# A change to a kernel

A Trainium2 kernel in raw Bass. Each change is traced through the code before it is run; then its result is given, and at the end why.

## The inputs

The reference program's inputs, by name, type and shape:

~~~text
x: float32 [8, 256, 128]
cond_256: float32 [8, 32]
L0_cond_rms_w: float32 [128]
L0_cond_wg_W: float32 [128, 8]
L0_cond_wg_b: float32 [8]
L0_cond_gg_W: float32 [32, 8]
L0_cond_gg_b: float32 [8]
L0_cond_W1: float32 [8, 128, 256]
L0_cond_b1: float32 [8, 256]
L0_cond_W2: float32 [8, 256, 256]
L0_cond_b2: float32 [8, 256]
L0_cond_W3: float32 [8, 256, 128]
L0_cond_b3: float32 [8, 128]
L1_cond_q_right: float32 [4, 32]
L1_cond_spectral_gate: float32 [1, 1, 1, 32]
~~~

## The kernel

This version passes the check below. Parts that the changes do not touch are left out, as marked.

~~~python
from contextlib import ExitStack
import concourse.bass as bass
from concourse import mybir
F32 = mybir.dt.float32
F16 = mybir.dt.float16
I32 = mybir.dt.int32
ALU = mybir.AluOpType
ACT = mybir.ActivationFunctionType
X_AXIS = mybir.AxisListType.X
P = 128
BATCH, SEQ, H = 8, 256, 128
TOKENS = BATCH * SEQ
COLS = TOKENS // P
E, M, G = 8, 256, 32
TOP_K = 2
PAIRS = TOP_K * COLS
MC = M // P
UNROLL = 6
NOW = 3
NUM_TILES = (TOP_K * TOKENS + E * (P - 1)) // P
TABLE = NUM_TILES + 1
QUAT = 4
# ... lines 23 to 31 stand in the diff
               (7, 2, 2, 2, True, 1), (14, 1, 1, 1, True, 1), (11, 2, 2, 1, True, -1), (6, 1, 1, 3, True, -1)]
RIGHT_PIECES = [(0, 4, 4, 0, True, 1), (1, 1, 3, 1, True, -1), (5, 5, 3, 0, False, 1),
                (7, 2, 2, 2, True, -1), (14, 1, 1, 1, True, -1), (11, 2, 2, 1, True, 1), (6, 1, 1, 3, True, 1)]
B1_AT = 0
W1_AT = B1_AT + MC
B2_AT = W1_AT + M
W2_AT = B2_AT + MC
EARLY_COLS = W2_AT + MC * M
W3_AT, B3_AT = 0, MC * H
LATE_COLS = B3_AT + H
EXPERT_COLS = EARLY_COLS + LATE_COLS
FIRST_STEADY = UNROLL - 2
LAST_STEP = NUM_TILES
# ... lines 45 to 53 stand in the diff
    engine.wait_ge(semaphore, count)
def moe_rotation(nc, x, cond, rms_w, wg_w, wg_b, gg_w, gg_b, w1, b1, w2, b2, w3, b3,
                 q_right, gate, out):
    y_rows = nc.dram_tensor("y_rows", (TOP_K * TOKENS + TABLE * P, H), F32, kind="Internal").ap()
    with ExitStack() as ctx:
        def sb(name, shape, dt=F32):
            return ctx.enter_context(nc.sbuf_tensor(name, shape, dt))
        def ps(name, shape):
            return ctx.enter_context(nc.psum_tensor(name, shape, F32))
        def sem(name):
            return ctx.enter_context(nc.semaphore(name))
        x_sb = sb("x_sb", [P, COLS, H])
        w3_sb = sb("w3_sb", [P, E * MC, H])
        b12_sb = sb("b12_sb", [2 * E * MC, P])
        b3_sb = sb("b3_sb", [E, H])
        rms_sb = sb("rms_sb", [H, 1])
        wg_sb = sb("wg_sb", [H, E])
        gate_b_sb = sb("gate_b_sb", [1, 2, E])
        gg_sb = sb("gg_sb", [G, E])
        cond_t = sb("cond_t", [G, BATCH])
        qr_t = sb("qr_t", [QD, QUAT])
        gate_t = sb("gate_t", [QD, 1])
        ident = sb("ident", [P, P])
        before = sb("before", [P, P], F16)
        ones16 = sb("ones16", [P, P], F16)
        ones_row = sb("ones_row", [1, P])
        lane_i = sb("lane_i", [P, P], I32)
        lane16 = sb("lane16", [P, P], F16)
# ... lines 82 to 89 stand in the diff
        spare = sb("spare", [P, TABLE])
        tiles_i = sb("tiles_i", [1, ROWS * UNROLL], I32)
        tiles_f = sb("tiles_f", [1, ROWS * UNROLL])
        zeros_e = sb("zeros_e", [P, E])
        x_sq = sb("x_sq", [P, COLS, H])
        x_t = sb("x_t", [H, COLS, P])
        wg_rms = sb("wg_rms", [H, E])
        cond_rep = sb("cond_rep", [G, BATCH, COLS])
        var = sb("var", [P, COLS])
        rms = sb("rms", [P, COLS])
        rstd = sb("rstd", [P, COLS])
# ... lines 101 to 106 stand in the diff
        expv = sb("expv", [P, COLS, E])
        row_sum = sb("row_sum", [P, COLS])
        weight = sb("weight", [P, TOP_K, COLS])
        key = sb("key", [P, COLS, E])
        key_max = sb("key_max", [P, COLS])
        chosen = sb("chosen", [P, TOP_K, COLS, E])
# ... lines 113 to 122 stand in the diff
        lane_of_i = sb("lane_of_i", [P, PAIRS], I32)
        tile_of_i = sb("tile_of_i", [P, PAIRS], I32)
        lane_hot = sb("lane_hot", [P, PAIRS, P], F16)
        tile_is = sb("tile_is", [P, PAIRS, TABLE], F16)
        tile_hot = sb("tile_hot", [P, PAIRS, TABLE], F16)
# ... lines 128 to 140 left out
        q_norm = sb("q_norm", [QD, 2])
        q_root = sb("q_root", [QD, 2])
        q_inv = sb("q_inv", [QD, 2])
        gate_inv = sb("gate_inv", [QD, 1])
        left = sb("left", [QD, QUAT * QUAT])
        right_t = sb("right_t", [QD, QUAT * QUAT])
        lr_prod = sb("lr_prod", [QD, QUAT, QUAT, QUAT])
        lr_sum = sb("lr_sum", [QD, QUAT, QUAT])
        coef = sb("coef", [QD, QUAT, QUAT])
        rot0 = sb("rot0", [H, H])
        rot = sb("rot", [H, H])
# ... lines 152 to 158 stand in the diff
        x_g = sb("x_g", [P, UNROLL, H])
        x_gt = sb("x_gt", [H, P])
        h1_t = sb("h1_t", [P, 2, MC, P])
# ... lines 162 to 169 stand in the diff
        s_router_in, s_quat_in = sem("router_weights_loaded"), sem("quaternions_loaded")
        s_bias_in, s_b3_in = sem("gate_biases_loaded"), sem("b3_loaded")
        s_w12, s_w3, s_b12 = sem("w1_w2_loaded"), sem("w3_loaded"), sem("b1_b2_loaded")
        s_b12tp, s_b12t = sem("b1_b2_transposed"), sem("b1_b2_placed")
        s_const = sem("constants_made")
        s_pool = sem("pool_steps")
        s_signed = sem("quaternion_signs_placed")
        s_sq = sem("x_squared")
        s_tr = sem("x_transposed")
        s_xt = sem("x_t_copied")
        s_wgr = sem("wg_rms_made")
        s_bias = sem("gate_bias_done")
        s_logit = sem("logits_done")
# ... lines 183 to 189 stand in the diff
        s_inv = sem("slots_inverted")
        s_tables, s_row = sem("tables_made"), sem("tile_rows_made")
        s_rot = sem("rotation_made")
# ... lines 193 to 199 stand in the diff
        s_l1, s_h1t = sem("layer1_done"), sem("h1_ready")
# ... lines 201 to 224 stand in the diff
            sp.dma_start(b3_sb[:, :], b3).then_inc(s_b3_in, 16)
            for layer, b in enumerate((b1, b2)):
                sp.dma_start(b12_sb[layer * E * MC:(layer + 1) * E * MC, :],
                             b.rearrange("e (c p) -> (e c) p", p=P)).then_inc(s_b12, 16)
            sp.dma_start(w3_sb[:, :, :], w3.rearrange("e (c p) h -> p (e c) h", p=P)).then_inc(s_w3, 16)
            sp.dma_start(experts[:, :, W1_AT:W1_AT + M], w1.rearrange("e h m -> h e m")).then_inc(s_w12, 16)
            for c in range(MC):
                at = W2_AT + c * M
                sp.dma_start(experts[:, :, at:at + M],
                             w2[:, c * P:(c + 1) * P, :].rearrange("e p m -> p e m")).then_inc(s_w12, 16)
# ... lines 235 to 247 stand in the diff
            pool.wait_ge(s_pool, 1)
            pool.affine_select(out=ident[:, :], in_=ident[:, :], compare_op=ALU.not_equal, fill=1.0,
                               base=0, pattern=[[-1, P]], channel_multiplier=1).then_inc(s_const, 1)
            pool.wait_ge(s_quat_in, 16 * 3)
            for table, q, pieces in ((left, cond_t, LEFT_PIECES), (right_t, qr_t, RIGHT_PIECES)):
                for first, stride, count, component, moves, sign in pieces:
# ... lines 254 to 257 left out
            last.then_inc(s_signed, 1)
# ... lines 259 to 261 left out
            pool.memset(ones_row[:, :], 1.0).then_inc(s_const, 1)
            pool.wait_ge(s_pool, 2)
            pool.tensor_copy(rev_e[:, :], rev_e_i[:, :]).then_inc(s_const, 1)
            pool.affine_select(out=before[:, :], in_=before[:, :], compare_op=ALU.is_ge, fill=0.0,
                               base=-1, pattern=[[1, P]], channel_multiplier=-1)
            pool.memset(ones16[:, :], 1.0)
            pool.memset(minus16[:, :], -1.0)
# ... lines 269 to 283 stand in the diff
            for k in range(TOP_K):
                pairs = slice(k * COLS, (k + 1) * COLS)
                pool.wait_ge(s_tile_is, k + 1)
                pool.tensor_tensor(tile_hot[:, pairs, :], tile_is[:, pairs, :],
                                   token1[:, :].unsqueeze(2).to_broadcast([P, COLS, TABLE]),
                                   ALU.mult).then_inc(s_tile_hot, 1)
# ... lines 290 to 302 left out
            for t in range(NUM_TILES + GATHERS_AHEAD):
# ... lines 304 to 306 left out
                    pool.wait_ge(s_tables, 3)
                if t >= GATHERS_AHEAD:
# ... lines 309 to 340 stand in the diff
            act.wait_ge(s_b12tp, 1)
            for layer, at in enumerate((B1_AT, B2_AT)):
                act.activation(experts[:, :, at:at + MC],
                               bank[0][:, layer * E * MC:(layer + 1) * E * MC].rearrange("p (e c) -> p e c", c=MC),
                               ACT.Copy).then_inc(s_b12t, 1)
            act.wait_ge(s_b3tp, 1)
            act.activation(b3_t[:, :], bank[1][:, 0:E], ACT.Copy).then_inc(s_b3t, 1)
# ... lines 348 to 361 stand in the diff
                    last = act.activation(h1_t[:, u % 2, c, :], bank[1 + u % 2][:, c * P:(c + 1) * P], ACT.Relu,
                                          bias=early_now[:, u % NOW, B1_AT + c:B1_AT + c + 1])
                last.then_inc(s_h1t, 1)
            def copy_tile_t(t, u):
                act.wait_ge(s_t0, t + 1)
                act.activation(x_gt[:, :], bank[0][:, 0:P], ACT.Copy).then_inc(s_xgt, 1)
            def relu2(t, u):
                for c in range(MC):
                    act.wait_ge(s_l2, t * MC + (c + 1))
                    act.activation(h2_t[:, c, :], bank[3 + c][:, 0:P], ACT.Relu,
                                   bias=early_now[:, u % NOW, B2_AT + c:B2_AT + c + 1]).then_inc(s_h2t, 1)
# ... lines 373 to 382 stand in the diff
                for u in range(FIRST_STEADY, FIRST_STEADY + UNROLL):
# ... lines 384 to 479 stand in the diff
            dve.tensor_scalar(lane_of_i[:, :], slot_i[:, :], P - 1, None, ALU.bitwise_and).then_inc(s_slot, 1)
            dve.wait_ge(s_slot, 2)
            for k in range(TOP_K):
                pairs = slice(k * COLS, (k + 1) * COLS)
                dve.tensor_tensor(tile_is[:, pairs, :],
                                  lane16[:, 0:TABLE].unsqueeze(1).to_broadcast([P, COLS, TABLE]),
                                  tile_of_i[:, pairs].unsqueeze(2).to_broadcast([P, COLS, TABLE]),
                                  ALU.is_equal).then_inc(s_tile_is, 1)
            for n in range(HOT_PARTS):
                pairs = slice(n * PAIRS // HOT_PARTS, (n + 1) * PAIRS // HOT_PARTS)
                shape = [P, PAIRS // HOT_PARTS, P]
                dve.tensor_tensor(lane_hot[:, pairs, :], lane16[:, :].unsqueeze(1).to_broadcast(shape),
# ... lines 492 to 498 stand in the diff
            dve.wait_ge(s_inv, 1)
            step(dve.tensor_copy(second[:, :], bank[3][:, 0:TABLE]))
            step(dve.tensor_tensor(filled[:, :], bank[2][:, 0:TABLE], second[:, :], ALU.add))
            dve.tensor_scalar(gather_row[:, :], filled[:, :], -1.0, 0.0, ALU.add, ALU.max).then_inc(s_tables, 1)
            dve.tensor_scalar(is_second[:, :], second[:, :], 0.0, float(TOKENS), ALU.is_gt, ALU.mult)
            step(dve.scalar_tensor_tensor(out=is_unused[:, :], in0=filled[:, :], scalar=0.0, in1=spare[:, :],
                                          op0=ALU.is_equal, op1=ALU.mult))
            dve.tensor_tensor(row_1[:, :], filled[:, :], is_second[:, :], ALU.add).then_inc(s_tables, 1)
# ... lines 507 to 518 stand in the diff
                                experts_flat[:, bass.ds(expert_col, EARLY_COLS)]).then_inc(s_early, 1)
            def bias3(t, u, lap):
                dve.wait_ge(s_l3, t + 1)
                wait_count(dve, s_late, t + 1)
                wait_count(dve, s_scatter[u % UNROLL], 16 * lap)
# ... lines 524 to 529 stand in the diff
            def step_tiles(i, u, lap, expert_col):
                if live(i + 2):
                    fetch_early(i + 2, u + 2, expert_col)
                if live(i - 1):
                    bias3(i - 1, u - 1, lap)
                if live(i + 2):
                    fetch_late(i + 2, u + 2, expert_col)
# ... lines 537 to 544 stand in the diff
                return dve.snap(register, min_val=0, max_val=(E - 1) * EXPERT_COLS)
            dve.reg_load(now, tile_col[0:1, 0:UNROLL])
# ... lines 547 to 552 stand in the diff
                for k in range(UNROLL):
# ... lines 554 to 557 left out
                for k in range(UNROLL):
# ... lines 559 to 577 stand in the diff
                pe.wait_ge(s_x[g], 16)
                wait_count(pe, s_xt, g - 1)
                for j in range(CPC):
                    last = pe.transpose(bank[g % 2][:, j * P:(j + 1) * P], x_sb[:, g * CPC + j, :], ident[:, :])
                last.then_inc(s_tr, 1)
            def gate_logits(g):
                pe.wait_ge(s_xt, g + 1)
                for c in range(g * CPC, (g + 1) * CPC):
# ... lines 586 to 594 stand in the diff
            gate_logits(0)
# ... lines 596 to 599 left out
            gate_logits(3).then_inc(s_logit, 1)
            pe.wait_ge(s_bias_in, 16 * 3)
            pe.wait_ge(s_const, 2)
            pe.matmul(bank[3][:, 0:E], cond_rep[:, :, :].rearrange("g b c -> g (b c)"), gg_sb[:, :],
# ... lines 604 to 659 stand in the diff
            def layer1(t, u):
                pe.wait_ge(s_early, t + 1)
                pe.wait_ge(s_xgt, t + 1)
                for m in range(MC):
                    at = W1_AT + m * P
                    last = pe.matmul(bank[1 + u % 2][:, m * P:(m + 1) * P], early_now[:, u % NOW, at:at + P], x_gt[:, :],
                                     start=True, stop=True)
                last.then_inc(s_l1, 1)
            def layer2(t, u):
                pe.wait_ge(s_h1t, t + 1)
                for m in range(MC):
# ... lines 671 to 674 left out
                    last.then_inc(s_l2, 1)
            def layer3(t, u):
                pe.wait_ge(s_late, t + 1)
                wait_count(pe, s_y, t - 1)
                for c in range(MC):
                    pe.wait_ge(s_h2t, t * MC + (c + 1))
                    at = W3_AT + c * H
                    last = pe.matmul(bank[5 + u % 2][:, 0:H], h2_t[:, c, :], late_now[:, u % UNROLL, at:at + H],
                                     start=c == 0, stop=c == MC - 1)
                last.then_inc(s_l3, 1)
            def step(i, u, lap):
                if live(i + 1):
# ... lines 687 to 696 stand in the diff
                for u in range(FIRST_STEADY, FIRST_STEADY + UNROLL):
# ... lines 698 to 703 stand in the diff
def kernel(**inputs):
# ... lines 705 to 717 left out
~~~

## The check

Each version is built for the chip and then run in the instruction-level simulator with its race detector on. The run must end, and the outputs must be finite and agree with the reference within bounds. A version can fail by a data race, a semaphore race, a deadlock, NaN or inf, wrong values, a read of memory that it has not written, or a refusal by the build. The simulator fills memory that was never written with NaN and refuses most reads of bytes that still belong to an earlier tile.

## Change 1, to the kernel above

~~~diff
--- before.py
+++ after.py
@@ -23,9 +23,11 @@
 QD = H // QUAT
 CHUNKS = 4
 CPC = COLS // CHUNKS
+LAST_PARTS = [(0, 4), (4, 8), (8, 12), (12, 14), (14, 16)]
+ACT_SQUARES = 2
 MASK = -3.0e38
 HOT_PARTS = 8
-GATHERS_AHEAD = 5
+GATHERS_AHEAD = 7
 EPS_RMS = 1e-6
 EPS_QUAT = 1e-8
 LEFT_PIECES = [(0, 4, 4, 0, True, 1), (1, 1, 3, 1, True, -1), (5, 5, 3, 0, False, 1),
@@ -45,9 +47,12 @@
 STEADY_TRIPS = (NUM_TILES - 2 - FIRST_STEADY) // UNROLL
 PEEL_AFTER = FIRST_STEADY + STEADY_TRIPS * UNROLL
 ROWS = -(-NUM_TILES // UNROLL)
-WARM_UPS = 24
+LOOP_WARM_UPS = 20
+WARM_UPS = 16
 def live(t):
     return not isinstance(t, int) or 0 <= t < NUM_TILES
+def transposes_last(i):
+    return isinstance(i, int) and i < 2
 def wait_count(engine, semaphore, count):
     if isinstance(count, int) and count <= 0:
         return
@@ -82,8 +87,6 @@
         rev_e_i = sb("rev_e_i", [P, E], I32)
         rev_e = sb("rev_e", [P, E])
         minus16 = sb("minus16", [P, P], F16)
-        thresh_i = sb("thresh_i", [P, COLS], I32)
-        thresh = sb("thresh", [P, COLS])
         token1_i = sb("token1_i", [P, COLS], I32)
         token1 = sb("token1", [P, COLS])
         spare_i = sb("spare_i", [P, TABLE], I32)
@@ -101,6 +104,9 @@
         logits = sb("logits", [P, COLS, E])
         best = sb("best", [P, TOP_K, COLS])
         rest = sb("rest", [P, COLS, E])
+        scaled_bias = sb("scaled_bias", [P, COLS, E])
+        off_best = sb("off_best", [P, COLS, E])
+        best_off = sb("best_off", [P, TOP_K, COLS])
         shifted = sb("shifted", [P, COLS, E])
         shifted_best = sb("shifted_best", [P, TOP_K, COLS])
         exp_best = sb("exp_best", [P, TOP_K, COLS])
@@ -113,10 +119,9 @@
         picks = sb("picks", [P, E, COLS], F16)
         picks_before = sb("picks_before", [P, E * COLS + 1], F16)
         zeros16 = sb("zeros16", [P, E * COLS], F16)
-        over = sb("over", [P, E, COLS])
-        tile_count = sb("tile_count", [P, E])
-        tile_end = sb("tile_end", [P, E])
-        tile_start = sb("tile_start", [P, E])
+        count_up = sb("count_up", [P, E], I32)
+        tile_count = sb("tile_count", [P, E], I32)
+        tile_bound = sb("tile_bound", [P, E + 1])
         position = sb("position", [P, E, COLS])
         pos_chosen = sb("pos_chosen", [P, TOP_K, COLS, E])
         slot_i = sb("slot_i", [P, PAIRS], I32)
@@ -152,7 +157,6 @@
         w3_t = sb("w3_t", [H, E * MC, P])
         b3_t = sb("b3_t", [H, E])
         b3_cols = sb("b3_cols", [H, E, P])
-        base = sb("base", [P, COLS, H])
         experts = sb("experts", [P, E, EXPERT_COLS])
         early_now = sb("early_now", [P, NOW, EARLY_COLS])
         late_now = sb("late_now", [P, UNROLL, LATE_COLS])
@@ -162,8 +166,7 @@
         h2_t = sb("h2_t", [P, MC, P])
         y = sb("y", [P, UNROLL, H])
         y_back = sb("y_back", [P, TOP_K, COLS, H])
-        partial = sb("partial", [P, COLS, H])
-        scaled = sb("scaled", [P, COLS, H])
+        weight_diag = sb("weight_diag", [P, COLS, P])
         out_sb = sb("out_sb", [P, COLS, H])
         bank = [ps(f"bank{n}", [P, 512]) for n in range(8)]
         s_x = [sem(f"x_loaded{g}") for g in range(CHUNKS)]
@@ -183,7 +186,7 @@
         s_var, s_rms, s_qn, s_qroot = sem("var_made"), sem("rms_made"), sem("q_norm_made"), sem("q_root_made")
         s_shift, s_exp, s_weight = sem("logits_shifted"), sem("exp_made"), sem("weights_made")
         s_pick = sem("picks_made")
-        s_rank = sem("ranks_done")
+        s_rank, s_count = sem("ranks_done"), sem("picks_counted")
         s_dve = sem("router_steps")
         s_slot, s_lane_hot, s_tile_is, s_tile_hot = (sem("slots_made"), sem("lanes_one_hot"), sem("tiles_compared"),
                                                      sem("tiles_one_hot"))
@@ -193,7 +196,6 @@
         s_w3tp, s_w3t = sem("w3_transposed"), sem("w3_t_copied")
         s_w3rp, s_w3r = sem("w3_rotated"), sem("w3_rot_copied")
         s_b3tp, s_b3t, s_b3rp, s_b3r = sem("b3_transposed"), sem("b3_spread"), sem("b3_rotated"), sem("b3_rows_copied")
-        s_xrp, s_base = sem("x_rotated"), sem("base_copied")
         s_gather = [sem(f"gathered{n}") for n in range(UNROLL)]
         s_early, s_late = sem("early_weights_fetched"), sem("late_weights_fetched")
         s_t0, s_xgt = sem("tile_transposed"), sem("tile_t_copied")
@@ -201,24 +203,29 @@
         s_l2, s_h2t = sem("layer2_half_done"), sem("h2_half_ready")
         s_l3, s_y = sem("layer3_done"), sem("y_ready")
         s_scatter = [sem(f"scattered{n}") for n in range(UNROLL)]
-        s_back = [sem(f"y_loaded{g}") for g in range(CHUNKS)]
-        s_scaled, s_partial, s_out, s_store = sem("second_scaled"), sem("partial_made"), sem("out_made"), sem("stored")
+        s_back = [[sem(f"y{k}_loaded{g}") for g in range(len(LAST_PARTS))] for k in range(TOP_K)]
+        s_diag, s_first, s_out, s_store = (sem("weight_diagonals_made"), sem("first_choice_added"), sem("out_made"),
+                                           sem("stored"))
         block = ctx.enter_context(nc.Block())
         x_rows = x.rearrange("b s h -> (b s) h")
         x_pc = x_rows.rearrange("(p c) h -> p c h", c=COLS)
         out_pc = out.rearrange("b s h -> (b s) h").rearrange("(p c) h -> p c h", c=COLS)
         def chunk(g):
             return slice(g * CPC, (g + 1) * CPC)
+        def out_psum(g, c):
+            at = (c - LAST_PARTS[g][0]) * H
+            return bank[(7 + g) % 8][:, at:at + H]
         @block.sync
         def _(sp):
             def load_x(g):
                 sp.dma_start(x_sb[:, chunk(g), :], x_pc[:, chunk(g), :]).then_inc(s_x[g], 16)
-            load_x(0)
-            load_x(1)
-            sp.dma_start(wg_sb[:, :], wg_w).then_inc(s_router_in, 16)
-            sp.dma_start(rms_sb[:, :], rms_w.rearrange("(h a) -> h a", a=1)).then_inc(s_router_in, 16)
-            load_x(2)
-            load_x(3)
+            for g in range(CHUNKS):
+                load_x(g)
+            sp.dma_start(cond_t[:, :], cond.rearrange("b g -> g b"),
+                         allow_slow_non_contiguous=True).then_inc(s_quat_in, 16)
+            sp.dma_start(qr_t[:, :], q_right.rearrange("q d -> d q"),
+                         allow_slow_non_contiguous=True).then_inc(s_quat_in, 16)
+            sp.dma_start(gate_t[:, :], gate.rearrange("a b c d -> d (a b c)")).then_inc(s_quat_in, 16)
             sp.dma_start(gg_sb[:, :], gg_w).then_inc(s_bias_in, 16)
             sp.dma_start(gate_b_sb[:, 0, :], wg_b.rearrange("(a e) -> a e", a=1)).then_inc(s_bias_in, 16)
             sp.dma_start(gate_b_sb[:, 1, :], gg_b.rearrange("(a e) -> a e", a=1)).then_inc(s_bias_in, 16)
@@ -235,13 +242,13 @@
             for n in range(UNROLL):
                 sp.wait_ge(s_scatter[n], 16 * len(range(n, NUM_TILES, UNROLL)))
             y_pc = y_rows[0:TOP_K * TOKENS, :].rearrange("(k p c) h -> p k c h", k=TOP_K, c=COLS)
-            for g in range(CHUNKS):
+            for g, (a, b) in enumerate(LAST_PARTS):
                 for k in range(TOP_K):
-                    sp.dma_start(y_back[:, k, chunk(g), :], y_pc[:, k, chunk(g), :]).then_inc(s_back[g], 16)
-            for g in range(CHUNKS):
+                    sp.dma_start(y_back[:, k, a:b, :], y_pc[:, k, a:b, :]).then_inc(s_back[k][g], 16)
+            for g, (a, b) in enumerate(LAST_PARTS):
                 sp.wait_ge(s_out, g + 1)
-                sp.dma_start(out_pc[:, chunk(g), :], out_sb[:, chunk(g), :]).then_inc(s_store, 16)
-            sp.wait_ge(s_store, 16 * CHUNKS)
+                sp.dma_start(out_pc[:, a:b, :], out_sb[:, a:b, :]).then_inc(s_store, 16)
+            sp.wait_ge(s_store, 16 * len(LAST_PARTS))
         @block.gpsimd
         def _(pool):
             pool.memset(ident[:, :], 0.0).then_inc(s_pool, 1)
@@ -269,15 +276,14 @@
             pool.memset(zeros16[:, :], 0.0)
             pool.memset(zeros_e[:, :], 0.0)
             pool.memset(picks_before[:, 0:1], 0.0)
+            pool.memset(tile_bound[:, 0:1], 0.0)
             pool.iota(lane_i[:, :], pattern=[[1, P]], base=0, channel_multiplier=0)
-            pool.iota(thresh_i[:, :], pattern=[[P, COLS]], base=0, channel_multiplier=0)
             pool.iota(token1_i[:, :], pattern=[[1, COLS]], base=1, channel_multiplier=COLS)
             pool.iota(tiles_i[:, :], pattern=[[1, ROWS * UNROLL]], base=0, channel_multiplier=0)
             pool.iota(spare_i[:, :], pattern=[[P, TABLE]], base=TOP_K * TOKENS + 1,
                       channel_multiplier=1).then_inc(s_pool, 1)
             pool.wait_ge(s_pool, 3)
             pool.tensor_copy(lane16[:, :], lane_i[:, :])
-            pool.tensor_copy(thresh[:, :], thresh_i[:, :])
             pool.tensor_copy(token1[:, :], token1_i[:, :])
             pool.tensor_copy(tiles_f[:, :], tiles_i[:, :])
             pool.tensor_copy(spare[:, :], spare_i[:, :]).then_inc(s_const, 1)
@@ -309,32 +315,20 @@
                     scatter(t - GATHERS_AHEAD)
         @block.scalar
         def _(act):
-            act.dma_start(cond_t[:, :], cond.rearrange("b g -> g b"),
-                          allow_slow_non_contiguous=True).then_inc(s_quat_in, 16)
-            act.dma_start(qr_t[:, :], q_right.rearrange("q d -> d q"),
-                          allow_slow_non_contiguous=True).then_inc(s_quat_in, 16)
-            act.dma_start(gate_t[:, :], gate.rearrange("a b c d -> d (a b c)")).then_inc(s_quat_in, 16)
+            act.dma_start(wg_sb[:, :], wg_w).then_inc(s_router_in, 16)
+            act.dma_start(rms_sb[:, :], rms_w.rearrange("(h a) -> h a", a=1)).then_inc(s_router_in, 16)
             act.wait_ge(s_const, 1)
             act.activation(warm[:, :], ident[:, 0:1], ACT.Sqrt)
             for g in range(CHUNKS):
-                act.wait_ge(s_x[g], 16)
-                act.activation(x_sq[:, chunk(g), :], x_sb[:, chunk(g), :], ACT.Square).then_inc(s_sq, 1)
+                if g < ACT_SQUARES:
+                    act.wait_ge(s_x[g], 16)
+                    act.activation(x_sq[:, chunk(g), :], x_sb[:, chunk(g), :], ACT.Square).then_inc(s_sq, 1)
                 act.wait_ge(s_tr, g + 1)
                 act.activation(x_t[:, chunk(g), :], bank[g % 2][:, :], ACT.Copy).then_inc(s_xt, 1)
-                if g == 1:
-                    act.wait_ge(s_qn, 1)
-                    act.activation(q_root[:, :], q_norm[:, :], ACT.Sqrt).then_inc(s_qroot, 1)
             act.wait_ge(s_var, 1)
             act.activation(rms[:, :], var[:, :], ACT.Sqrt).then_inc(s_rms, 1)
-            for g in range(CHUNKS):
-                act.wait_ge(s_w3tp, g + 1)
-                act.activation(w3_t[:, chunk(g), :], bank[6 + g % 2][:, :], ACT.Copy).then_inc(s_w3t, 1)
-            for g in range(CHUNKS):
-                act.wait_ge(s_w3rp, g + 1)
-                at = EARLY_COLS + W3_AT
-                act.activation(experts[:, g * E // CHUNKS:(g + 1) * E // CHUNKS, at:at + MC * H],
-                               bank[6 + g % 2][:, :].rearrange("p (e n) -> p e n", n=MC * H),
-                               ACT.Copy).then_inc(s_w3r, 1)
+            act.wait_ge(s_qn, 1)
+            act.activation(q_root[:, :], q_norm[:, :], ACT.Sqrt).then_inc(s_qroot, 1)
             act.wait_ge(s_shift, 2)
             act.activation(expv[:, :, :], shifted[:, :, :], ACT.Exp)
             act.activation(exp_best[:, :, :], shifted_best[:, :, :], ACT.Exp).then_inc(s_exp, 1)
@@ -348,14 +342,20 @@
             act.wait_ge(s_b3t, 1)
             act.activation(b3_cols[:, :, :], b3_t[:, :].unsqueeze(2).to_broadcast([H, E, P]),
                            ACT.Copy).then_inc(s_b3t, 1)
+            for g in range(CHUNKS):
+                act.wait_ge(s_w3tp, g + 1)
+                act.activation(w3_t[:, chunk(g), :], bank[6 + g % 2][:, :], ACT.Copy).then_inc(s_w3t, 1)
+            for g in range(CHUNKS):
+                act.wait_ge(s_w3rp, g + 1)
+                at = EARLY_COLS + W3_AT
+                act.activation(experts[:, g * E // CHUNKS:(g + 1) * E // CHUNKS, at:at + MC * H],
+                               bank[6 + g % 2][:, :].rearrange("p (e n) -> p e n", n=MC * H),
+                               ACT.Copy).then_inc(s_w3r, 1)
             for g in range(2):
                 act.wait_ge(s_b3rp, g + 1)
                 at = EARLY_COLS + B3_AT
                 act.activation(experts[:, 4 * g:4 * g + 4, at:at + H],
                                bank[6 + g][:, :].rearrange("p (e h) -> p e h", h=H), ACT.Copy).then_inc(s_b3r, 1)
-            for g in range(CHUNKS):
-                act.wait_ge(s_xrp, g + 1)
-                act.activation(base[:, chunk(g), :], bank[6 + g % 2][:, :], ACT.Copy).then_inc(s_base, 1)
             def relu1(t, u):
                 act.wait_ge(s_l1, t + 1)
                 for c in range(MC):
@@ -373,10 +373,12 @@
             def step(i, u):
                 if live(i + 1):
                     relu1(i + 1, u + 1)
-                if live(i + 2):
+                if live(i + 2) and not transposes_last(i):
                     copy_tile_t(i + 2, u + 2)
                 if live(i):
                     relu2(i, u)
+                if live(i + 2) and transposes_last(i):
+                    copy_tile_t(i + 2, u + 2)
             for i in range(-2, FIRST_STEADY):
                 step(i, i)
             with act.Fori(0, STEADY_TRIPS) as n:
@@ -384,96 +386,101 @@
                     step(n * UNROLL + u, u)
             for i in range(PEEL_AFTER, LAST_STEP + 1):
                 step(i, i)
-            act.wait_ge(s_weight, 1)
-            for g in range(CHUNKS):
-                act.wait_ge(s_back[g], 16 * TOP_K)
-                for c in range(g * CPC, (g + 1) * CPC):
-                    last = act.activation(scaled[:, c, :], y_back[:, 1, c, :], ACT.Copy,
-                                          scale=weight[:, 1, c:c + 1])
-                last.then_inc(s_scaled, 1)
         @block.vector
         def _(dve):
             steps = [0]
             def step(instruction, filler=None):
                 steps[0] += 1
                 instruction.then_inc(s_dve, 1)
+                if filler is not None:
+                    filler()
                 dve.wait_ge(s_dve, steps[0])
             def over_e(ap):
                 return ap.unsqueeze(2).to_broadcast([P, COLS, E])
+            dve.wait_ge(s_router_in, 16 * 2)
+            dve.tensor_scalar(wg_rms[:, :], wg_sb[:, :], rms_sb[:, :], None, ALU.mult).then_inc(s_wgr, 1)
+            for g in range(CHUNKS):
+                if g >= ACT_SQUARES:
+                    dve.wait_ge(s_x[g], 16)
+                    dve.tensor_tensor(x_sq[:, chunk(g), :], x_sb[:, chunk(g), :], x_sb[:, chunk(g), :],
+                                      ALU.mult).then_inc(s_sq, 1)
+                dve.wait_ge(s_sq, g + 1)
+                last = dve.tensor_reduce(var[:, chunk(g)], x_sq[:, chunk(g), :], X_AXIS, ALU.add)
+            step(last)
+            dve.tensor_scalar(var[:, :], var[:, :], 1.0 / H, EPS_RMS, ALU.mult, ALU.add).then_inc(s_var, 1)
             dve.wait_ge(s_quat_in, 16 * 3)
             dve.tensor_tensor(q_sq[:, 0:BATCH], cond_t[:, :], cond_t[:, :], ALU.mult)
             step(dve.tensor_tensor(q_sq[:, BATCH:], qr_t[:, :], qr_t[:, :], ALU.mult))
             dve.tensor_reduce(q_norm[:, 0:1], q_sq[:, 0:BATCH], X_AXIS, ALU.add)
             step(dve.tensor_reduce(q_norm[:, 1:2], q_sq[:, BATCH:], X_AXIS, ALU.add))
             dve.tensor_scalar(q_norm[:, :], q_norm[:, :], EPS_QUAT, None, ALU.add).then_inc(s_qn, 1)
-            dve.wait_ge(s_router_in, 16 * 2)
-            dve.tensor_scalar(wg_rms[:, :], wg_sb[:, :], rms_sb[:, :], None, ALU.mult).then_inc(s_wgr, 1)
-            for g in range(CHUNKS):
-                dve.wait_ge(s_sq, g + 1)
-                last = dve.tensor_reduce(var[:, chunk(g)], x_sq[:, chunk(g), :], X_AXIS, ALU.add)
-            step(last)
-            dve.tensor_scalar(var[:, :], var[:, :], 1.0 / H, EPS_RMS, ALU.mult, ALU.add).then_inc(s_var, 1)
-            dve.wait_ge(s_signed, 1)
-            dve.wait_ge(s_qroot, 1)
-            dve.reciprocal(q_inv[:, :], q_root[:, :])
-            step(dve.tensor_tensor(lr_prod[:, :, :, :],
-                                   left[:, :].rearrange("d (i k) -> d i k", k=QUAT).unsqueeze(1).to_broadcast([QD, QUAT, QUAT, QUAT]),
-                                   right_t[:, :].rearrange("d (j k) -> d j k", k=QUAT).unsqueeze(2).to_broadcast([QD, QUAT, QUAT, QUAT]),
-                                   ALU.mult))
-            dve.tensor_tensor(gate_inv[:, :], q_inv[:, 1:2], gate_t[:, :], ALU.mult)
-            step(dve.tensor_reduce(lr_sum[:, :, :], lr_prod[:, :, :, :], X_AXIS, ALU.add))
-            step(dve.tensor_scalar(coef[:, :, :], lr_sum[:, :, :], q_inv[:, 0:1], gate_inv[:, :], ALU.mult, ALU.mult))
-            for j in range(QUAT):
-                last = dve.tensor_tensor(rot0[QD * j:QD * (j + 1), :].rearrange("p (i d) -> p i d", i=QUAT),
+            dve.wait_ge(s_rms, 1)
+            dve.wait_ge(s_bias, 1)
+            step(dve.tensor_tensor(scaled_bias[:, :, :], bank[3][:, 0:E].unsqueeze(1).to_broadcast([P, COLS, E]),
+                                   over_e(rms[:, :]), ALU.mult))
+            dve.wait_ge(s_logit, 1)
+            step(dve.tensor_tensor(logits[:, :, :], bank[2][:, 0:P].rearrange("p (c e) -> p c e", e=E),
+                                   scaled_bias[:, :, :], ALU.add))
+            dve.wait_ge(s_const, 3)
+            rev = rev_e[:, :].unsqueeze(1).to_broadcast([P, COLS, E])
+            def pick(k, source, fillers):
+                step(dve.tensor_reduce(best[:, k, :], source[:, :, :], X_AXIS, ALU.max), fillers[0])
+                step(dve.tensor_tensor(key[:, :, :], source[:, :, :], over_e(best[:, k, :]), ALU.is_equal), fillers[1])
+                step(dve.tensor_tensor(key[:, :, :], key[:, :, :], rev, ALU.mult), fillers[2])
+                step(dve.tensor_reduce(key_max[:, :], key[:, :, :], X_AXIS, ALU.max), fillers[3])
+                step(dve.tensor_tensor(chosen[:, k, :, :], rev, over_e(key_max[:, :]), ALU.is_equal), fillers[4])
+            def spread(j):
+                return dve.tensor_tensor(rot0[QD * j:QD * (j + 1), :].rearrange("p (i d) -> p i d", i=QUAT),
                                          ident[0:QD, 0:QD].unsqueeze(1).to_broadcast([QD, QUAT, QD]),
                                          coef[:, j, :].unsqueeze(2).to_broadcast([QD, QUAT, QD]), ALU.mult)
-            step(last)
-            dve.tensor_tensor(rot[:, :], rot0[:, :], ident[:, :], ALU.add).then_inc(s_rot, 1)
-            dve.wait_ge(s_rms, 1)
-            step(dve.reciprocal(rstd[:, :], rms[:, :]))
-            dve.wait_ge(s_logit, 1)
-            step(dve.tensor_tensor(logits[:, :, :], bank[2][:, 0:P].rearrange("p (c e) -> p c e", e=E),
-                                   over_e(rstd[:, :]), ALU.mult))
-            dve.wait_ge(s_bias, 1)
-            step(dve.tensor_tensor(logits[:, :, :], logits[:, :, :],
-                                   bank[3][:, 0:E].unsqueeze(1).to_broadcast([P, COLS, E]), ALU.add))
-            dve.wait_ge(s_const, 3)
-            rev = rev_e[:, :].unsqueeze(1).to_broadcast([P, COLS, E])
-            for k, source in enumerate((logits, rest)):
-                step(dve.tensor_reduce(best[:, k, :], source[:, :, :], X_AXIS, ALU.max))
-                equal = dve.tensor_tensor(key[:, :, :], source[:, :, :], over_e(best[:, k, :]), ALU.is_equal)
-                if k == 0:
-                    step(equal, dve.tensor_tensor(shifted[:, :, :], logits[:, :, :], over_e(best[:, 0, :]),
-                                                  ALU.subtract).then_inc(s_shift, 1))
-                else:
-                    step(equal, dve.tensor_tensor(shifted_best[:, :, :], best[:, :, :],
-                                                  best[:, 0, :].unsqueeze(1).to_broadcast([P, TOP_K, COLS]),
-                                                  ALU.subtract).then_inc(s_shift, 1))
-                step(dve.tensor_tensor(key[:, :, :], key[:, :, :], rev, ALU.mult))
-                step(dve.tensor_reduce(key_max[:, :], key[:, :, :], X_AXIS, ALU.max))
-                step(dve.tensor_tensor(chosen[:, k, :, :], rev, over_e(key_max[:, :]), ALU.is_equal))
-                if k == 0:
-                    step(dve.scalar_tensor_tensor(out=rest[:, :, :], in0=chosen[:, 0, :, :], scalar=MASK,
-                                                  in1=logits[:, :, :], op0=ALU.mult, op1=ALU.add))
+            def quaternion_product():
+                dve.wait_ge(s_signed, 1)
+                dve.tensor_tensor(
+                    lr_prod[:, :, :, :],
+                    left[:, :].rearrange("d (i k) -> d i k", k=QUAT).unsqueeze(1).to_broadcast([QD, QUAT, QUAT, QUAT]),
+                    right_t[:, :].rearrange("d (j k) -> d j k", k=QUAT).unsqueeze(2).to_broadcast([QD, QUAT, QUAT, QUAT]),
+                    ALU.mult)
+            def invert_norms():
+                dve.wait_ge(s_qroot, 1)
+                dve.reciprocal(q_inv[:, :], q_root[:, :])
+            pick(0, logits, [
+                lambda: dve.reciprocal(rstd[:, :], rms[:, :]),
+                lambda: dve.tensor_tensor(off_best[:, :, :], logits[:, :, :], over_e(best[:, 0, :]), ALU.subtract),
+                invert_norms,
+                lambda: dve.tensor_tensor(shifted[:, :, :], off_best[:, :, :], over_e(rstd[:, :]),
+                                          ALU.mult).then_inc(s_shift, 1),
+                quaternion_product])
+            step(dve.scalar_tensor_tensor(out=rest[:, :, :], in0=chosen[:, 0, :, :], scalar=MASK,
+                                          in1=logits[:, :, :], op0=ALU.mult, op1=ALU.add),
+                 lambda: dve.tensor_tensor(gate_inv[:, :], q_inv[:, 1:2], gate_t[:, :], ALU.mult))
+            pick(1, rest, [
+                lambda: dve.tensor_reduce(lr_sum[:, :, :], lr_prod[:, :, :, :], X_AXIS, ALU.add),
+                lambda: dve.tensor_tensor(best_off[:, :, :], best[:, :, :],
+                                          best[:, 0, :].unsqueeze(1).to_broadcast([P, TOP_K, COLS]), ALU.subtract),
+                lambda: dve.tensor_scalar(coef[:, :, :], lr_sum[:, :, :], q_inv[:, 0:1], gate_inv[:, :],
+                                          ALU.mult, ALU.mult),
+                lambda: dve.tensor_tensor(shifted_best[:, :, :], best_off[:, :, :],
+                                          rstd[:, :].unsqueeze(1).to_broadcast([P, TOP_K, COLS]),
+                                          ALU.mult).then_inc(s_shift, 1),
+                lambda: (spread(0), spread(1))])
             step(dve.tensor_tensor(picks[:, :, :].rearrange("p e c -> p c e"), chosen[:, 0, :, :],
-                                   chosen[:, 1, :, :], ALU.add))
+                                   chosen[:, 1, :, :], ALU.add), lambda: (spread(2), spread(3)))
             dve.wait_ge(s_const, 4)
             dve.tensor_tensor_scan(picks_before[:, 1:], picks[:, :, :].rearrange("p e c -> p (e c)"),
                                    zeros16[:, :], 0.0, ALU.add, ALU.add).then_inc(s_pick, 1)
+            dve.tensor_tensor(rot[:, :], rot0[:, :], ident[:, :], ALU.add).then_inc(s_rot, 1)
+            dve.wait_ge(s_count, 1)
+            step(dve.tensor_scalar(count_up[:, :], bank[4][:, 0:E], float(P - 1), None, ALU.add))
+            step(dve.tensor_scalar(tile_count[:, :], count_up[:, :], P.bit_length() - 1, None, ALU.arith_shift_right))
+            step(dve.tensor_tensor_scan(tile_bound[:, 1:], tile_count[:, :], zeros_e[:, :], 0.0, ALU.add, ALU.add))
             dve.wait_ge(s_rank, 1)
-            step(dve.tensor_tensor(over[:, :, :], bank[4][:, 0:E].unsqueeze(2).to_broadcast([P, E, COLS]),
-                                   thresh[:, :].unsqueeze(1).to_broadcast([P, E, COLS]), ALU.is_gt))
-            step(dve.tensor_reduce(tile_count[:, :], over[:, :, :], X_AXIS, ALU.add))
-            step(dve.tensor_tensor_scan(tile_end[:, :], tile_count[:, :], zeros_e[:, :], 0.0, ALU.add, ALU.add))
-            step(dve.tensor_tensor(tile_start[:, :], tile_end[:, :], tile_count[:, :], ALU.subtract))
             step(dve.scalar_tensor_tensor(
-                out=position[:, :, :], in0=tile_start[:, :].unsqueeze(2).to_broadcast([P, E, COLS]),
+                out=position[:, :, :], in0=tile_bound[:, 0:E].unsqueeze(2).to_broadcast([P, E, COLS]),
                 scalar=float(P), in1=bank[5][:, 0:P].rearrange("p (e c) -> p e c", e=E),
                 op0=ALU.mult, op1=ALU.add))
-            for k in range(TOP_K):
-                last = dve.tensor_tensor(pos_chosen[:, k, :, :], chosen[:, k, :, :],
-                                         position[:, :, :].rearrange("p e c -> p c e"), ALU.mult)
-            step(last)
+            step(dve.tensor_tensor(
+                pos_chosen[:, :, :, :], chosen[:, :, :, :],
+                position[:, :, :].rearrange("p e c -> p c e").unsqueeze(1).to_broadcast([P, TOP_K, COLS, E]), ALU.mult))
             step(dve.tensor_reduce(slot_i[:, :], pos_chosen[:, :, :, :].rearrange("p k c e -> p (k c) e"),
                                    X_AXIS, ALU.max))
             dve.tensor_scalar(tile_of_i[:, :], slot_i[:, :], 7, None, ALU.arith_shift_right).then_inc(s_slot, 1)
@@ -492,7 +499,7 @@
                                   lane_of_i[:, pairs].unsqueeze(2).to_broadcast(shape),
                                   ALU.is_equal).then_inc(s_lane_hot, 1)
             step(dve.tensor_tensor(ended[:, :, :], tiles_f[:, :].unsqueeze(2).to_broadcast([1, ROWS * UNROLL, E]),
-                              tile_end[0:1, :].unsqueeze(1).to_broadcast([1, ROWS * UNROLL, E]), ALU.is_ge))
+                              tile_bound[0:1, 1:].unsqueeze(1).to_broadcast([1, ROWS * UNROLL, E]), ALU.is_ge))
             step(dve.tensor_reduce(expert_f[:, :], ended[:, :, :], X_AXIS, ALU.add))
             dve.tensor_scalar(tile_col[:, :], expert_f[:, :], float(E - 1), float(EXPERT_COLS),
                               ALU.min, ALU.mult).then_inc(s_row, 1)
@@ -507,12 +514,6 @@
             dve.wait_ge(s_tables, 2)
             dve.scalar_tensor_tensor(out=scatter_row[:, :], in0=row_1[:, :], scalar=-1.0, in1=is_unused[:, :],
                                      op0=ALU.add, op1=ALU.add).then_inc(s_tables, 1)
-            dve.wait_ge(s_exp, 1)
-            step(dve.tensor_reduce(row_sum[:, :], expv[:, :, :], X_AXIS, ALU.add))
-            step(dve.reciprocal(row_sum[:, :], row_sum[:, :]))
-            dve.tensor_tensor(weight[:, :, :], exp_best[:, :, :],
-                              row_sum[:, :].unsqueeze(1).to_broadcast([P, TOP_K, COLS]),
-                              ALU.mult).then_inc(s_weight, 1)
             def fetch_early(t, u, expert_col):
                 wait_count(dve, s_h2t, (t - (NOW - 1)) * MC)
                 dve.tensor_copy(early_now[:, u % NOW, :],
@@ -524,6 +525,9 @@
                 dve.tensor_tensor(y[:, u % UNROLL, :], bank[5 + u % 2][:, 0:H], late_now[:, u % UNROLL, B3_AT:B3_AT + H],
                                   ALU.add).then_inc(s_y, 1)
             def fetch_late(t, u, expert_col):
+                if u == 0:
+                    dve.wait_ge(s_w3r, CHUNKS)
+                    dve.wait_ge(s_b3r, 2)
                 wait_count(dve, s_y, t - (UNROLL - 1))
                 dve.tensor_copy(late_now[:, u % UNROLL, :],
                                 experts_flat[:, bass.ds(expert_col + EARLY_COLS, LATE_COLS)]).then_inc(s_late, 1)
@@ -537,8 +541,6 @@
             dve.wait_ge(s_row, 1)
             dve.wait_ge(s_w12, 16 * 3)
             dve.wait_ge(s_b12t, 2)
-            dve.wait_ge(s_w3r, CHUNKS)
-            dve.wait_ge(s_b3r, 2)
             experts_flat = experts[:, :, :].rearrange("p e n -> p (e n)")
             now, ahead = [[dve.alloc_register(f"{name}{k}") for k in range(UNROLL)] for name in ("now", "ahead")]
             def column(register):
@@ -547,6 +549,12 @@
             dve.reg_load(ahead, tile_col[0:1, UNROLL:2 * UNROLL])
             for i in range(-2, FIRST_STEADY):
                 step_tiles(i, i, (i - 1) // UNROLL, column(now[i + 2]))
+            dve.wait_ge(s_exp, 1)
+            step(dve.tensor_reduce(row_sum[:, :], expv[:, :, :], X_AXIS, ALU.add))
+            step(dve.reciprocal(row_sum[:, :], row_sum[:, :]))
+            dve.tensor_tensor(weight[:, :, :], exp_best[:, :, :],
+                              row_sum[:, :].unsqueeze(1).to_broadcast([P, TOP_K, COLS]),
+                              ALU.mult).then_inc(s_weight, 1)
             for k in range(UNROLL):
                 dve.reg_mov(now[k], ahead[k])
             with dve.Fori(0, STEADY_TRIPS) as n:
@@ -559,19 +567,18 @@
                     dve.reg_mov(now[k], ahead[k])
             for i in range(PEEL_AFTER, LAST_STEP + 1):
                 step_tiles(i, i, (i - 1) // UNROLL, column(now[(i + 2) % UNROLL]))
-            dve.wait_ge(s_base, CHUNKS)
             dve.wait_ge(s_weight, 1)
-            for g in range(CHUNKS):
-                dve.wait_ge(s_back[g], 16 * TOP_K)
-                for c in range(g * CPC, (g + 1) * CPC):
-                    last = dve.scalar_tensor_tensor(out=partial[:, c, :], in0=y_back[:, 0, c, :],
-                                                    scalar=weight[:, 0, c:c + 1], in1=base[:, c, :],
+            for c in range(COLS):
+                dve.tensor_scalar(weight_diag[:, c, :], ident[:, :], weight[:, 0, c:c + 1], None,
+                                  ALU.mult).then_inc(s_diag, 1)
+            for g, (a, b) in enumerate(LAST_PARTS):
+                dve.wait_ge(s_back[1][g], 16)
+                dve.wait_ge(s_first, g + 1)
+                for c in range(a, b):
+                    last = dve.scalar_tensor_tensor(out=out_sb[:, c, :], in0=y_back[:, 1, c, :],
+                                                    scalar=weight[:, 1, c:c + 1], in1=out_psum(g, c),
                                                     op0=ALU.mult, op1=ALU.add)
-                last.then_inc(s_partial, 1)
-                dve.wait_ge(s_partial, g + 1)
-                dve.wait_ge(s_scaled, g + 1)
-                dve.tensor_tensor(out_sb[:, chunk(g), :], partial[:, chunk(g), :], scaled[:, chunk(g), :],
-                                  ALU.add).then_inc(s_out, 1)
+                last.then_inc(s_out, 1)
         @block.tensor
         def _(pe):
             def transpose_x(g):
@@ -586,9 +593,11 @@
                     last = pe.matmul(bank[2][:, c * E:(c + 1) * E], x_t[:, c, :], wg_rms[:, :],
                                      start=True, stop=True)
                 return last
+            def keep_busy(count):
+                for n in range(count):
+                    pe.transpose(bank[7][:, 0:P], ident[:, :], ident[:, :])
             pe.wait_ge(s_const, 1)
-            for n in range(WARM_UPS):
-                pe.transpose(bank[7][:, 0:P], ident[:, :], ident[:, :])
+            keep_busy(WARM_UPS)
             transpose_x(0)
             transpose_x(1)
             pe.wait_ge(s_wgr, 1)
@@ -604,56 +613,55 @@
                       start=True, stop=False)
             pe.matmul(bank[3][:, 0:E], ones_row[:, :], gate_b_sb[:, 0, :], start=False, stop=False)
             pe.matmul(bank[3][:, 0:E], ones_row[:, :], gate_b_sb[:, 1, :], start=False, stop=True).then_inc(s_bias, 1)
+            pe.wait_ge(s_b3_in, 16)
+            pe.transpose(bank[1][:, 0:E], b3_sb[:, :], ident[0:E, 0:E]).then_inc(s_b3tp, 1)
+            pe.wait_ge(s_b12, 16 * 2)
+            pe.transpose(bank[0][:, 0:2 * E * MC], b12_sb[:, :], ident[0:2 * E * MC, 0:2 * E * MC]).then_inc(s_b12tp, 1)
             pe.wait_ge(s_w3, 16)
             for g in range(CHUNKS):
                 wait_count(pe, s_w3t, g - 1)
                 for j in range(CPC):
                     last = pe.transpose(bank[6 + g % 2][:, j * P:(j + 1) * P], w3_sb[:, g * CPC + j, :], ident[:, :])
                 last.then_inc(s_w3tp, 1)
-            pe.wait_ge(s_b3_in, 16)
-            pe.transpose(bank[1][:, 0:E], b3_sb[:, :], ident[0:E, 0:E]).then_inc(s_b3tp, 1)
-            pe.wait_ge(s_b12, 16 * 2)
-            pe.transpose(bank[0][:, 0:2 * E * MC], b12_sb[:, :], ident[0:2 * E * MC, 0:2 * E * MC]).then_inc(s_b12tp, 1)
             pe.wait_ge(s_const, 4)
             pe.wait_ge(s_pick, 1)
             at_start = picks_before[:, 0:E * COLS:COLS]
+            pe.matmul(bank[4][:, 0:E], ones16[:, :], picks_before[:, COLS::COLS], start=True, stop=False)
+            pe.matmul(bank[4][:, 0:E], minus16[:, :], at_start, start=False, stop=True).then_inc(s_count, 1)
             pe.matmul(bank[5][:, 0:P], before[:, :], picks[:, :, :].rearrange("p e c -> p (e c)"),
                       start=True, stop=False)
             pe.matmul(bank[5][:, 0:P], ones16[:, :], picks_before[:, 0:E * COLS], start=False, stop=False)
             pe.matmul(bank[5][:, 0:P].rearrange("p (e c) -> p e c", e=E), minus16[:, :],
-                      at_start.unsqueeze(2).to_broadcast([P, E, COLS]), start=False, stop=True)
-            pe.matmul(bank[4][:, 0:E], ones16[:, :], picks_before[:, COLS::COLS], start=True, stop=False)
-            pe.matmul(bank[4][:, 0:E], minus16[:, :], at_start, start=False, stop=True).then_inc(s_rank, 1)
-            pe.wait_ge(s_rot, 1)
-            for g in range(CHUNKS):
+                      at_start.unsqueeze(2).to_broadcast([P, E, COLS]), start=False, stop=True).then_inc(s_rank, 1)
+            def rotate_w3(g):
                 pe.wait_ge(s_w3t, CHUNKS)
                 wait_count(pe, s_w3r, g - 1)
                 for j in range(CPC):
                     last = pe.matmul(bank[6 + g % 2][:, j * P:(j + 1) * P], w3_t[:, g * CPC + j, :], rot[:, :],
                                      start=True, stop=True)
                 last.then_inc(s_w3rp, 1)
+            def rotate_b3(g):
+                pe.wait_ge(s_b3t, 2)
+                pe.wait_ge(s_w3r, 3 + g)
+                for j in range(4):
+                    last = pe.matmul(bank[6 + g][:, j * H:(j + 1) * H], b3_cols[:, 4 * g + j, :], rot[:, :],
+                                     start=True, stop=True)
+                last.then_inc(s_b3rp, 1)
+            pe.wait_ge(s_rot, 1)
+            between = [(rotate_w3, 0), (rotate_w3, 1), (rotate_w3, 2), (rotate_w3, 3), (rotate_b3, 0), (rotate_b3, 1)]
             for n in range(PAIRS):
-                if n % (PAIRS // HOT_PARTS) == 0:
-                    pe.wait_ge(s_lane_hot, n * HOT_PARTS // PAIRS + 1)
+                part, first = divmod(n, PAIRS // HOT_PARTS)
+                if first == 0:
+                    if part < len(between):
+                        between[part][0](between[part][1])
+                    pe.wait_ge(s_lane_hot, part + 1)
                 if n % COLS == 0:
                     pe.wait_ge(s_tile_hot, n // COLS + 1)
                 last = pe.matmul(bank[2 + n // COLS][:, 0:TABLE], lane_hot[:, n, :], tile_hot[:, n, :],
                                  start=n % COLS == 0, stop=n % COLS == COLS - 1)
             last.then_inc(s_inv, 1)
-            pe.wait_ge(s_b3t, 2)
-            for g in range(2):
-                pe.wait_ge(s_w3r, 3 + g)
-                for j in range(4):
-                    last = pe.matmul(bank[6 + g][:, j * H:(j + 1) * H], b3_cols[:, 4 * g + j, :], rot[:, :],
-                                     start=True, stop=True)
-                last.then_inc(s_b3rp, 1)
-            for g in range(CHUNKS):
-                pe.wait_ge(s_b3r, min(g + 1, 2))
-                wait_count(pe, s_base, g - 1)
-                for j in range(CPC):
-                    last = pe.matmul(bank[6 + g % 2][:, j * H:(j + 1) * H], x_t[:, g * CPC + j, :], rot[:, :],
-                                     start=True, stop=True)
-                last.then_inc(s_xrp, 1)
+            pe.wait_ge(s_b3r, 2)
+            keep_busy(LOOP_WARM_UPS)
             def transpose_tile(t, u, lap):
                 pe.wait_ge(s_gather[u % UNROLL], 16 * (lap + 1))
                 pe.transpose(bank[0][:, 0:P], x_g[:, u % UNROLL, :], ident[:, :]).then_inc(s_t0, 1)
@@ -687,10 +695,12 @@
                     layer1(i + 1, u + 1)
                 if live(i - 1):
                     layer3(i - 1, u - 1)
-                if live(i + 2):
+                if live(i + 2) and not transposes_last(i):
                     transpose_tile(i + 2, u + 2, lap)
                 if live(i):
                     layer2(i, u)
+                if live(i + 2) and transposes_last(i):
+                    transpose_tile(i + 2, u + 2, lap)
             for i in range(-2, FIRST_STEADY):
                 step(i, i, (i + 2) // UNROLL)
             with pe.Fori(0, STEADY_TRIPS) as n:
@@ -698,6 +708,16 @@
                     step(n * UNROLL + u, u, n + (u + 2) // UNROLL)
             for i in range(PEEL_AFTER, LAST_STEP + 1):
                 step(i, i, (i + 2) // UNROLL)
+            for g, (a, b) in enumerate(LAST_PARTS):
+                for c in range(a, b):
+                    pe.matmul(out_psum(g, c), x_t[:, c, :], rot[:, :], start=c == a, stop=False)
+            for g, (a, b) in enumerate(LAST_PARTS):
+                pe.wait_ge(s_back[0][g], 16)
+                for c in range(a, b):
+                    pe.wait_ge(s_diag, c + 1)
+                    last = pe.matmul(out_psum(g, c), weight_diag[:, c, :], y_back[:, 0, c, :],
+                                     start=False, stop=c == b - 1)
+                last.then_inc(s_first, 1)
 INPUTS = ["x", "cond_256", "L0_cond_rms_w", "L0_cond_wg_W", "L0_cond_wg_b", "L0_cond_gg_W", "L0_cond_gg_b",
           "L0_cond_W1", "L0_cond_b1", "L0_cond_W2", "L0_cond_b2", "L0_cond_W3", "L0_cond_b3",
           "L1_cond_q_right", "L1_cond_spectral_gate"]
~~~

### Trace

1. The hunks in order.
- Constants: `LAST_PARTS` gives parts 4,4,4,2,2. `ACT_SQUARES` is 2, `GATHERS_AHEAD` goes 5 to 7, and warm-ups split into 16 and 20.
- `transposes_last` is added.
- Buffers: `thresh`, `over`, `tile_end`, `tile_start`, `base`, `partial` and `scaled` go. `scaled_bias`, `off_best`, `best_off`, `count_up`, I32 `tile_count`, `tile_bound` and `weight_diag` come.
- Semaphores: `s_count`, `s_diag`, `s_first` and per-choice `s_back` come; `s_xrp`, `s_base`, `s_scaled` and `s_partial` go.
- SP and ACT exchange small loads, and the output leaves in five parts.
- Pool: a memset of `tile_bound[:, 0:1]`.
- ACT: two squares, a later q_root, w3 copies after b3, a reordered step, no final scaling.
- DVE: two squares, scaled-logit routing with fillers, shift-based tile counts, a later weight, a new ending.
- PE: transposes reordered, bank 4 before bank 5, rotations placed between inversion parts, output sums in banks 7,0,1,2,3.

2. Space: three `[P, COLS, H]` buffers leave (24 KiB per partition) and `weight_diag` adds 8 KiB. The total falls.

3. Gathers. NUM_TILES is 5112//128 = 39. Pool issues gather(t), then scatter(t-7). Slot t%6 last held tile t-6, and scatter(t-8) is the newest scatter before gather(t); ahead of gather(6) and gather(7) there is none, so scatter order no longer covers the slots of those two. A wait on `s_t0` in the gather would. Its body is left out, so nothing is concluded. If that wait exists, can it lock? Gather(t) would need transpose t-6 in PE step t-8, behind layer3(t-9). The y slots that needs are freed by scatters around t-17, issued long before. There is no cycle.

4. `transposes_last`. At i=-2 PE transposes tile 0. At i=-1 it does layer1(0), then transpose 1. At i=0 it does layer1(1), layer2(0), transpose 2, and ACT follows with relu1(1), relu2(0), copy 2. `x_gt` is rewritten after relu1(i+1) has waited for `s_l1` i+2. Bank 0 is rewritten after layer1 has waited for `s_xgt`. In the steady loop i is not an int, and the loop starts at 4 anyway, so the old order stands.

5. Squares. ACT raises `s_sq` to 1 and 2. DVE raises it to 3 only after its own wait for 2 at g=1, then to 4. Each value has a single source, so no semaphore race arises.

6. ACT and DVE order. DVE raises `s_var`, then `s_qn`, then waits `s_rms`. ACT gives rms, then q_root, then waits `s_shift` 2. DVE reaches its second shift without needing anything later from ACT, and `s_signed` needs only Pool and the quaternion loads. No cycle.

7. Routing algebra. Logits become raw + bias·rms, and multiplying by 1/rms restores the old value. Ranking is unchanged up to rounding, because rms is positive. `shifted` and `shifted_best` are both rescaled by `rstd`.

8. Tile counts. (count+127)>>7 is the ceiling of count/128, as the threshold sum gave. `tile_bound[:, 0:1]` is zeroed ahead of Pool's later `s_const` increments, and DVE waits for 4. Columns 1 to 8 come from the scan, which has a `step`. Bank 4 is read after `s_count` while PE writes bank 5, a different bank.

9. Fillers. `step` increments `s_dve` on its instruction, issues the filler, then waits for the instruction's count only. A filler is therefore covered by the next step's wait, not its own. The Trainium skill's VectorE page says the drain does not make a same-engine read-after-write safe, and that a semaphore is the ordering. Each pair:
- `rstd` is filler 0 of pick 0. `shifted`, filler 3, follows the waits of steps 2 and 3. Covered.
- `off_best` is filler 1, covered by step 3's wait.
- `q_inv` is filler 2; `gate_inv` comes two steps on. Covered.
- `lr_prod` is the last filler of pick 0; the `rest` step covers it for `lr_sum`.
- `lr_sum` is filler 0 of pick 1 and `gate_inv` is older; `coef`, filler 2, follows step 2's wait. Covered.
- `best_off` is filler 1, covered for filler 3 by step 3.
- `coef` is covered for `spread(0)` by step 4.

10. The last pair: `spread(2), spread(3)` is the filler of the `picks` step. They write `rot0[64:96]` and `rot0[96:128]`, after the `picks` instruction. The wait of that step is met by `picks`, which precedes them. Next come `dve.wait_ge(s_const, 4)`, a Pool count, and the scan with `.then_inc(s_pick, 1)`. Then `dve.tensor_tensor(rot[:, :], rot0[:, :], ident[:, :], ALU.add)` reads all 128 partitions of `rot0`.

11. Does anything wait between? `s_pick` is waited on by PE, not by DVE here. `s_count`, which would follow through PE, is waited on only after `rot`. Spreads 0 and 1 are covered by the `picks` wait; 2 and 3 are not. The removed code had `step(last)` after the four spreads, just before `rot`, and that wait is gone. The scan stands between. The skill measured that one intervening op removes stale reads on the chip, but it names no such ordering as a synchronisation, and the detector asks what orders the accesses. No semaphore does.

12. PE rotations. `rotate_w3(0)` writes bank 6 after `s_w3t` 4; g=2 waits `s_w3r` 1; `rotate_b3(0)` waits 3 and `rotate_b3(1)` waits 4. `keep_busy` reuses bank 7 after `s_b3r` 2. For these copies ACT needs only PE's `s_w3tp`, `s_w3rp` and `s_b3rp`, so they run through. `fetch_late` with u=0 waits for both copies before the first late read.

13. Ending. Bank 0 was read by copy 38, seen through `s_xgt` 39. Banks 1 and 2 are covered by `s_h1t` 39, and bank 3 by `s_h2t`. Each bank has one `start` at c==a, so later columns overwrite with clear bits and the diagonal products add. DVE reads a part after `s_first` g+1 while PE is in another bank. `weight` is waited on through `s_weight`, and one operand in PSUM is legal.

14. Weighing. The values, banks and waits elsewhere close on printed lines. The gather's slot wait is unseen. The fault met first is the unordered read of `rot0` partitions 64 to 127 by `rot`, present on every schedule. The expected result is a data race report. The remaining doubt is whether the detector accepts DVE order with an instruction between.

Verdict before the run: it fails with a data race (chance of passing: 17 in 100).

### Result

The version failed with a data race.

~~~text
RaceCondition: Single-core race (core 0)
READ(rot0) without proper synchronization with prior op WRITE(rot0) which is DVE instruction #40, but this READ is only synchronized with DVE instructions through #39.
Prior Instruction I-773 : DVE TensorTensor out=[dt.float32@rot0_set+8192:[[128, 32], [1, 128]]] in=[dt.float32@ident_set:[[128, 32], [0, 4], [1, 32]], dt.float32@coef_set+8:[[16, 32], [1, 4], [0, 32]]] op=AluOpType.mult 
Current Instruction I-778 : DVE TensorTensor out=[dt.float32@rot_set:[[128, 128], [1, 128]]] in=[dt.float32@rot0_set:[[128, 128], [1, 128]], dt.float32@ident_set:[[128, 128], [1, 128]]] op=AluOpType.add  update:S[rotation_made]++1
~~~

## Trying a fix

Steps 10 and 11 found this fault. I-773 (DVE #40) is `spread(2)`, by its offsets `rot0_set+8192` and `coef_set+8`; I-778 is the `rot` add, covered only through #39, the `picks` step. Waiting on the scan's `s_pick` increment covers both late spreads.

~~~diff
--- before.py
+++ after.py
@@ -469,4 +469,5 @@
             dve.tensor_tensor_scan(picks_before[:, 1:], picks[:, :, :].rearrange("p e c -> p (e c)"),
                                    zeros16[:, :], 0.0, ALU.add, ALU.add).then_inc(s_pick, 1)
+            dve.wait_ge(s_pick, 1)
             dve.tensor_tensor(rot[:, :], rot0[:, :], ident[:, :], ALU.add).then_inc(s_rot, 1)
             dve.wait_ge(s_count, 1)
~~~

The scan follows `spread(2)` and `spread(3)` on DVE, so its completion covers both before `rot` reads `rot0`. It is the only increment of `s_pick`, and it needs nothing after the new wait, so no deadlock arises. The other filler pairs already have covering waits. The remaining risk is a fault hidden behind the first: chiefly the left-out slot wait of the gathers, now 7 ahead, or the early expert fetch beside ACT's writes. A pass is likely. Chance of passing: 83 in 100.

The patched version passed the check.

The run confirms that the awaited `s_pick` increment orders `spread(2)` and `spread(3)` before `rot`; the patched version was not run on a chip. The patch cures the fault. It adds one wait on DVE, and no line of the change is undone. No other filler needs mending. The gathers' slot wait stayed a guess at left-out lines; no hunk was tested alone.

## Why change 1 failed

The rule is that on DVE a wait or an explicit drain must cover a same-engine write before its read; that this read lacks such cover comes from the message. The Trainium skill's VectorE page says that the drain does not make such a read safe, but measured that one intervening DVE op removes the staleness. The scan intervenes, so likely only the checker objects. Before the change, `step(last)` on the fourth spread protected `rot`.

The trace in hindsight. Steps 10 and 11 decided it, and they hold.

Step 9 is false at "`gate_inv` comes two steps on": `invert_norms` fills the third step of `pick(0, ...)`, and `gate_inv` fills the `rest` step, three steps later. Its conclusion, covered, holds.

Step 3 left the gather's slot wait to unprinted lines. The patched version keeps that code and passed, so the simulator accepts it. The message settles step 14's doubt: the detector does not accept DVE order with an instruction between.

To carry over. When independent work is slotted between an instruction and its wait, the wait covers the instruction and not the filler. For each filler's output, find an increment, on the filler itself or on a later compute instruction of its engine, that is awaited before the first read, directly or through another engine, or, where the same engine reads, an explicit drain of that engine before that read. Look above all at the last filler of a chain.
